# A change to a kernel

A Trainium2 kernel in raw Bass. Each change is traced through the code before it is run; then its result is given, and at the end why.

## The inputs

The reference program's inputs, by name, type and shape:

~~~text
x: float32 [128, 64, 128]
ctx_1024: float32 [128, 64, 128]
L0_xattn_sa_wq: float32 [128, 128]
L0_xattn_sa_bq: float32 [128]
L0_xattn_sa_wk: float32 [128, 128]
L0_xattn_sa_bk: float32 [128]
L0_xattn_sa_wv: float32 [128, 128]
L0_xattn_sa_bv: float32 [128]
L0_xattn_sa_wo: float32 [128, 128]
L0_xattn_sa_bo: float32 [128]
L0_xattn_ca_wq: float32 [128, 128]
L0_xattn_ca_bq: float32 [128]
L0_xattn_ca_wk: float32 [128, 128]
L0_xattn_ca_bk: float32 [128]
L0_xattn_ca_wv: float32 [128, 128]
L0_xattn_ca_bv: float32 [128]
L0_xattn_ca_wo: float32 [128, 128]
L0_xattn_ca_bo: float32 [128]
L0_xattn_ln1_g: float32 [128]
L0_xattn_ln1_b: float32 [128]
L0_xattn_ln2_g: float32 [128]
L0_xattn_ln2_b: float32 [128]
L0_xattn_ln3_g: float32 [128]
L0_xattn_ln3_b: float32 [128]
L0_xattn_router_w: float32 [128, 8]
L0_xattn_router_b: float32 [8]
L0_xattn_e_w1: float32 [8, 128, 512]
L0_xattn_e_b1: float32 [8, 512]
L0_xattn_e_w2: float32 [8, 512, 128]
L0_xattn_e_b2: float32 [8, 128]
L1_xattn_wq: float32 [128, 128]
L1_xattn_bq: float32 [128]
L1_xattn_wk: float32 [128, 128]
L1_xattn_bk: float32 [128]
L1_xattn_wv: float32 [128, 128]
L1_xattn_bv: float32 [128]
L1_xattn_wo: float32 [128, 128]
L1_xattn_bo: float32 [128]
L1_xattn_ln1_g: float32 [128]
L1_xattn_ln1_b: float32 [128]
L1_xattn_ln2_g: float32 [128]
L1_xattn_ln2_b: float32 [128]
L1_xattn_w1: float32 [128, 512]
L1_xattn_b1: float32 [512]
L1_xattn_w2: float32 [512, 128]
L1_xattn_b2: float32 [128]
~~~

## The kernel

This version passes the check below. Parts that the changes do not touch are left out, as marked.

~~~python
from contextlib import ExitStack
import concourse.bass as bass
from concourse import mybir
F32 = mybir.dt.float32
BF16 = mybir.dt.bfloat16
ALU = mybir.AluOpType
ACT = mybir.ActivationFunctionType
AX = mybir.AxisListType
P = 128
D = 128
NBATCH, SEQ = 128, 64
T = NBATCH * SEQ
# ... lines 13 to 16 left out
GP = GT // P
NG = T // GT
# ... lines 19 to 21 left out
SCALE = float(HD) ** -0.5
EPS = 1e-5
I32, U32 = mybir.dt.int32, mybir.dt.uint32
TT = T // P
TU = 8
# ... lines 27 to 32 stand in the diff
RT = 1024
RB = 4
MASKED = -1.0e30
def beyond(count, least):
    return not isinstance(count, int) or count > least
def before(count, end):
    return not isinstance(count, int) or count < end
# ... lines 40 to 43 left out
    def sb(self, name, shape, dt=F32):
        return self.ctx.enter_context(self.nc.sbuf_tensor(self.prefix + name, shape, dt))
    def ps(self, name, shape, dt=F32):
        return self.ctx.enter_context(self.nc.psum_tensor(self.prefix + name, shape, dt))
    def sem(self, name):
        self.sems.append(self.ctx.enter_context(self.nc.semaphore(self.prefix + name)))
        return self.sems[-1]
# ... lines 51 to 61 left out
def over_groups(eng, step, peeled=1, tail=1):
# ... lines 63 to 69 left out
class LayerNorm:
    def __init__(self, n, name, y, gain, shift, consts):
        self.y, self.gain, self.shift, self.consts = y, gain, shift, consts
        self.tick = n.sb(name + "_tick", [1, 1])
# ... lines 74 to 84 left out
        self.rstd_ready = n.sem(name + "_rstd_ready")
        self.nb_ready = n.sem(name + "_nb_ready")
# ... lines 87 to 89 left out
    def dve_statistics(self, dve, g, u, k, y_ready, count):
        dve.wait_ge(y_ready, count)
# ... lines 92 to 94 left out
    def dve_moments(self, dve, g, u, k):
        dve.wait_ge(self.stats_ready, g + 1)
        if beyond(k, 0):
            dve.wait_ge(self.nb_ready, g - 1)
# ... lines 99 to 102 left out
    def pool_rstd(self, pool, g, u, k):
# ... lines 104 to 107 left out
        pool.tensor_tensor(self.rstd[:, u, :], self.mv[:, u, :, 1], self.consts.eps[:, 0:GP],
                           ALU.add).then_inc(self.var_ready, 1)
        pool.wait_ge(self.var_ready, g + 1)
        pool.tensor_tensor(self.rstd[:, u, :], self.rstd[:, u, :], self.consts.minus_half[:, 0:GP],
                           ALU.pow).then_inc(self.rstd_ready, 1)
        pool.wait_ge(self.rstd_ready, g + 1)
        pool.tensor_tensor(self.nb[:, u, :], self.neg[:, u, :], self.rstd[:, u, :], ALU.mult).then_inc(
            self.nb_ready, 1)
    def act_scale(self, act, g, u, k):
        act.wait_ge(self.nb_ready, g + 1)
# ... lines 118 to 123 left out
    def pool_gain(self, pool, g, u, k, free):
# ... lines 125 to 127 left out
        pool.tensor_tensor(self.zg[:, u], self.z[:, u], gain, ALU.mult).then_inc(self.zg_ready, 1)
        pool.wait_ge(self.zg_ready, g + 1)
        free(g, u, k)
        pool.tensor_tensor(self.out[:, :, :], self.zg[:, u], shift, ALU.add).then_inc(self.out_ready, 1)
def load_constants(nc, n, c, w):
# ... lines 133 to 139 left out
    c.eps = n.sb("eps", [P, 3 * GP])
# ... lines 141 to 169 left out
    with nc.psum_tensor("bias_gain", [P, 3], F32) as bg, nc.Block() as block:
        @block.sync
        def _(sp):
            for name, t in c.mat.items():
                sp.dma_start(t[:, :], dram[name]).then_inc(ld, 16)
            for name, t in c.col.items():
                sp.dma_start(t[:, :], dram[name].rearrange("(p o) -> p o", o=1)).then_inc(ld, 16)
            for name, t in c.row.items():
                sp.dma_start(t[:, :], dram[name].rearrange("(o d) -> o d", o=1).broadcast_to([P, D])).then_inc(ld, 16)
            sp.dma_start(c.rw[:, :], dram["rw"]).then_inc(ld, 16)
            sp.dma_start(c.rb[:, :], dram["rb"].rearrange("(o d) -> o d", o=1).broadcast_to([P, E])).then_inc(ld, 16)
            sp.wait_ge(ld, 16 * nloads)
        @block.tensor
        def _(pe):
            pe.wait_ge(ld, 16 * nloads)
            for i, name in enumerate(("q", "k", "v")):
                mm = pe.matmul(bg[:, i:i + 1], c.mat["l1_w" + name][:, :], c.col["l1_ln1_b"][:, 0:1],
                               start=True, stop=True)
            mm.then_inc(shifted, 1)
        @block.gpsimd
        def _(pool):
            pool.memset(c.minus_half[:, :], -0.5)
            pool.memset(c.minus_one[:, :], -1.0)
            pool.memset(c.eps[:, :], EPS)
            pool.iota(c.rowi[:, :], [[0, 1]], base=0, channel_multiplier=1).then_inc(made, 1)
            pool.iota(c.coli[:, :], [[1, SEQ]], base=0, channel_multiplier=0).then_inc(made, 1)
            pool.iota(c.headi[:, :, :], [[1, H], [0, HD]], base=0, channel_multiplier=0).then_inc(made, 1)
            pool.memset(c.ident[:, :], 0.0).then_inc(made, 1)
            pool.wait_ge(made, 4)
            pool.affine_select(out=c.ident[:, :], in_=c.ident[:, :], compare_op=ALU.not_equal, fill=1.0, base=0,
                               pattern=[[-1, P]], channel_multiplier=1).then_inc(made, 1)
        @block.vector
        def _(dve):
# ... lines 203 to 237 left out
            for i, name in enumerate(("q", "k", "v")):
                bias = c.col["l1_b" + name]
                dve.tensor_tensor(bias[:, :], bias[:, :], bg[:, i:i + 1], ALU.add).then_inc(shifted, 1)
# ... lines 241 to 243 left out
def attention_phase(nc, c, tag, layer, q_src, kv_src, x_src, out_tok, out_tr, causal, gain, shift, store_y):
# ... lines 245 to 247 left out
    with ExitStack() as ctx:
# ... lines 249 to 287 left out
        xb_ready, y_ready = n.sem("xb_ready"), n.sem("y_ready")
# ... lines 289 to 292 left out
        with nc.Block() as block:
            @block.sync
            def _(sp):
                def load_q(g):
                    if beyond(g, 0):
                        sp.wait_ge(q_ready, g)
                    sp.dma_start(qx[:, :], q_src[:, bass.ts(g, GT)]).then_inc(in_q, 16)
                def load_k(g):
                    if beyond(g, 0):
                        sp.wait_ge(k_ready, g)
                    sp.dma_start(kx[:, :], kv_src[:, bass.ts(g, GT)]).then_inc(in_k, 16)
                def load_v(g):
                    if beyond(g, 0):
                        sp.wait_ge(v_ready, g)
                    sp.dma_start(vin[:, :], kv_src[:, bass.ts(g, GT)]).then_inc(in_v, 16)
                def load_x(g, u, k):
                    if beyond(k, 0):
                        sp.wait_ge(xb_ready, g - 1)
                    sp.dma_start(xr[:, u], x_v[bass.ds(g, 1)].rearrange("o p t d -> p (o t) d")).then_inc(in_x[u], 16)
                def store(g, u):
                    if store_y:
                        sp.wait_ge(y_ready, g + 1)
# ... lines 315 to 318 left out
                    sp.dma_start(tok_v[bass.ds(g, 1)].rearrange("o p t d -> p (o t) d"), src).then_inc(
                        tok_out[u], 16)
                    sp.wait_ge(xt_ready, g + 1)
                    sp.dma_start(out_tr[:, bass.ts(g, GT)], xt[:, u, :]).then_inc(tr_out[u], 16)
# ... lines 323 to 330 left out
                def step(g, u, k, first, last):
                    if before(g, NG - 2):
                        load_q(g + 2)
                        if before(g, NG - 3):
                            load_k(g + 3)
                    if not last:
                        load_v(g + 1)
                    if before(g, NG - 2):
                        load_x(g + 2, u, k + 1)
                    if beyond(k, 0):
                        store(g - 2, u)
# ... lines 342 to 348 left out
            def _(pe):
                def scores(g, h):
# ... lines 351 to 355 left out
                    for b in range(QB):
                        t = SEQ * (QB * h + b)
                        for r in range(4):
                            rows = slice(32 * r, 32 * r + 32)
# ... lines 360 to 362 left out
                    if causal:
                        for f in range(2):
                            for r in range(4):
                                rows = slice(32 * r, 32 * r + 32)
# ... lines 367 to 440 left out
                def step(g, last):
# ... lines 442 to 444 left out
                    if not last:
                        if beyond(g, 1):
                            pe.wait_ge(y_ready, g - 1)
# ... lines 448 to 465 left out
                    else:
                        pe.wait_ge(y_ready, g - 1)
# ... lines 468 to 488 left out
                pe.wait_ge(y_ready, NG - 1)
# ... lines 490 to 493 left out
                pe.wait_ge(y_ready, NG)
                turn_x(NG - 1)
            @block.scalar
            def _(act):
# ... lines 498 to 507 left out
                def copy_v(g):
# ... lines 509 to 511 left out
                    for j in range(2):
                        half = slice(64 * j, 64 * j + 64)
# ... lines 514 to 579 left out
            def _(dve):
# ... lines 581 to 596 left out
                def normalise(g, h, u, k):
# ... lines 598 to 602 left out
                    dve.tensor_tensor(ot[:, GT // 2 * h:GT // 2 * h + GT // 2], ps_o[:, GT // 2:GT], ov[:, h, :],
                                      ALU.mult).then_inc(ot_ready, 1)
                def residual(g, u, k):
# ... lines 606 to 609 left out
                    dve.tensor_tensor(y[:, u], ps_g[:, :].rearrange("p (t d) -> p t d", t=GP), xb[:, u],
                                      ALU.add).then_inc(y_ready, 1)
# ... lines 612 to 618 left out
                dve.tensor_tensor(bob[:, :], ps_g[:, 0:D], bo[:, :], ALU.add).then_inc(bob_ready, 1)
# ... lines 620 to 658 left out
            def _(pool):
                def mask_k(g, h, u):
# ... lines 661 to 665 left out
                    for j in range(2):
                        ins = pool.tensor_tensor(kb[:, j, cols], kt[:, u, cols],
                                                 c.side[:, 2 + j:3 + j].broadcast_to([P, GT // 2]), ALU.mult)
                    ins.then_inc(kb_ready, 1)
                def mask_q(g, h, u):
# ... lines 671 to 675 left out
                    for a in range(2):
                        ins = pool.tensor_tensor(qb[:, QB * h:QB * h + QB, a, :],
# ... lines 678 to 680 left out
                def spread(quad, h):
# ... lines 682 to 684 left out
                    pool.tensor_tensor(rcx[:, h], rc[:, h, None, :].broadcast_to([P, QB, SEQ]),
                                       c.own[:, :, None].broadcast_to([P, QB, SEQ]), ALU.mult).then_inc(rcx_ready, 1)
                def add_bias(g, u, k):
                    pool.wait_ge(in_x[u], 16 * (k + 1))
                    if beyond(k, 0):
                        pool.wait_ge(y_ready, g - 1)
                    pool.tensor_tensor(xb[:, u], xr[:, u], bob[:, None, :].broadcast_to([P, GP, D]),
                                       ALU.add).then_inc(xb_ready, 1)
# ... lines 693 to 701 left out
                def step(g, u, k, first, last):
                    if not first:
                        spread(g * 2 - 2, 0)
                    if beyond(k, 0):
                        ln.pool_rstd(pool, g - 2, u, k - 1)
                    if not last:
                        mask_q(g + 1, 0, 1 - u)
                        mask_q(g + 1, 1, 1 - u)
                        mask_k(g + 1, 1, 1 - u)
                    if beyond(k, 0):
                        ln.pool_gain(pool, g - 2, u, k - 1, out_free)
                    if not first:
                        spread(g * 2 - 1, 1)
                    add_bias(g, u, k)
                    if before(g, NG - 2):
                        mask_k(g + 2, 0, u)
# ... lines 718 to 725 left out
def route_phase(nc, c, r, tag, xt_src, experts):
    with ExitStack() as ctx:
        n = Names(nc, ctx, tag)
        rx = n.sb("rx", [P, RB, RT])
        ps_l = n.ps("ps_l", [P, TT, E])
        ps_rank = n.ps("ps_rank", [P, TT, E])
        ps_tot = n.ps("ps_tot", [P, TT, E])
        ps_tok = n.ps("ps_tok", [P, NT])
        w = {m: n.sb("w_" + m, [P, TT, E]) for m in ("lg", "sh", "ex", "p", "eq", "key", "m1", "rest", "m2", "both",
                                                     "slot")}
        v = {m: n.sb("v_" + m, [P, TT]) for m in ("mx", "sum", "inv", "p1", "k1", "p2", "k2", "dp", "ed", "den")}
        order = n.sb("order", [P, TT, E])
        tot = n.sb("tot", [P, E, TT])
        keep = n.sb("keep", [P, E, TT])
        above = n.sb("above", [P, E, TT])
        start = n.sb("start", [P, E, TT])
        ce = {m: n.sb("ce_" + m, [P, E]) for m in ("rows", "tiles", "end", "base", "one")}
        cei = n.sb("cei", [P, E], I32)
        sloti = n.sb("sloti", [P, 2, TT], I32)
        rowi = n.sb("rowi", [P, 2, 2, TT], I32)
        rowf = n.sb("rowf", [P, 2, 2, TT])
        slotf = n.sb("slotf", [P, 2, TT])
        tri = n.sb("tri", [P, P])
        ones = n.sb("ones", [P, P])
        numi = n.sb("numi", [P, NT], I32)
# ... lines 751 to 756 stand in the diff
        row_hot = n.sb("row_hot", [P, HOT, P])
        tile_hot = n.sb("tile_hot", [P, HOT, NT])
        in_r = [n.sem(f"in_r{i}") for i in range(RB)]
        lg_ready, made, chain, work_ready = n.sem("lg_ready"), n.sem("made"), n.sem("chain"), n.sem("work_ready")
        exp_done, both_ready, rank_ready = n.sem("exp_done"), n.sem("both_ready"), n.sem("rank_ready")
        hot_ready, hot_used = n.sem("hot_ready"), n.sem("hot_used")
        with nc.Block() as block:
            @block.sync
            def _(sp):
                def load(g, u):
                    if beyond(g, RB - 1):
                        sp.wait_ge(lg_ready, g - RB + 1)
                    sp.dma_start(rx[:, u, :], xt_src[:, bass.ts(g, RT)]).then_inc(in_r[u], 16)
                for u in range(RB):
                    load(u, u)
                with sp.Fori(1, T // RT // RB) as k:
                    for u in range(RB):
                        load(k * RB + u, u)
                sp.dma_start(r.experts[:, :, W1:W1 + FF], experts[0].rearrange("e p f -> p e f")).then_inc(
                    r.loaded, 16)
                sp.dma_start(r.experts[:, :, B1:B1 + FC], experts[1].rearrange("p (e c) -> p e c", e=E)).then_inc(
                    r.loaded, 16)
                for e in range(E):
                    sp.dma_start(r.experts[:, e, W2:W2 + FF].rearrange("p (c d) -> p c d", c=FC),
                                 experts[2][e].rearrange("(c p) d -> p c d", p=P)).then_inc(r.loaded, 16)
                sp.dma_start(r.experts[:, :, B2:B2 + D], experts[3].rearrange("(o e) d -> o e d", o=1).broadcast_to(
                    [P, E, D])).then_inc(r.loaded, 16)
            @block.tensor
            def _(pe):
# ... lines 786 to 799 left out
                def hot(m, s, first, last):
                    pe.wait_ge(hot_ready, m + 1)
                    pe.matmul(ps_tok[:, :], row_hot[:, s, :], tile_hot[:, s, :], start=first,
                              stop=last).then_inc(hot_used, 1)
# ... lines 804 to 811 left out
            def _(act):
                act.wait_ge(work_ready, 1)
                act.activation(w["ex"][:, :, :], w["sh"][:, :, :], ACT.Exp).then_inc(exp_done, 1)
                act.wait_ge(work_ready, 2)
                act.activation(v["ed"][:, :], v["dp"][:, :], ACT.Exp).then_inc(exp_done, 1)
            @block.vector
            def _(dve):
                steps = [0]
                def linked(ins):
                    steps[0] += 1
                    ins.then_inc(chain, 1)
                    dve.wait_ge(chain, steps[0])
# ... lines 824 to 830 left out
                dve.wait_ge(lg_ready, T // RT)
# ... lines 832 to 851 left out
                dve.tensor_tensor(w["both"][:, :, :], w["m1"][:, :, :], w["m2"][:, :, :], ALU.add).then_inc(
# ... lines 853 to 855 left out
                linked(dve.tensor_scalar(v["den"][:, :], v["ed"][:, :], 1.0, None, ALU.add))
                linked(dve.reciprocal(r.weight[:, 0, :], v["den"][:, :]))
                dve.tensor_tensor(r.weight[:, 1, :], v["ed"][:, :], r.weight[:, 0, :], ALU.mult)
                dve.wait_ge(rank_ready, 1)
                linked(dve.tensor_copy(tot[:, :, :], ps_tot[:, :, :].rearrange("p t e -> p e t")))
                linked(dve.tensor_tensor_scan(above[:, :, :].rearrange("p e t -> p (e t)"),
                                              keep[:, :, :].rearrange("p e t -> p (e t)"),
                                              tot[:, :, :].rearrange("p e t -> p (e t)"), 0.0, ALU.mult, ALU.add))
                linked(dve.tensor_scalar(ce["rows"][:, :], above[:, :, TT - 1], float(P - 1), None, ALU.add))
                linked(dve.tensor_copy(cei[:, :], ce["rows"][:, :]))
                linked(dve.tensor_scalar(cei[:, :], cei[:, :], 7, None, ALU.logical_shift_right))
                linked(dve.tensor_copy(ce["tiles"][:, :], cei[:, :]))
                linked(dve.tensor_tensor_scan(ce["end"][:, :], ce["one"][:, :], ce["tiles"][:, :], 0.0, ALU.mult,
                                              ALU.add))
                linked(dve.tensor_tensor(ce["base"][:, :], ce["end"][:, :], ce["tiles"][:, :], ALU.subtract))
                linked(dve.tensor_scalar(ce["base"][:, :], ce["base"][:, :], float(P), None, ALU.mult))
                linked(dve.tensor_tensor(start[:, :, :], above[:, :, :], tot[:, :, :], ALU.subtract))
                linked(dve.tensor_tensor(start[:, :, :], start[:, :, :],
                                         ce["base"][:, :, None].broadcast_to([P, E, TT]), ALU.add))
                linked(dve.tensor_tensor(w["slot"][:, :, :], ps_rank[:, :, :],
                                         start[:, :, :].rearrange("p e t -> p t e"), ALU.add))
                for choice, m_n in enumerate(("m1", "m2")):
# ... lines 878 to 884 stand in the diff
                tile_of = rowf[:, 0].rearrange("p c t -> p (c t)")
                row_of = rowf[:, 1].rearrange("p c t -> p (c t)")
                linked(dve.tensor_tensor(after[:, :, :], num[0:1, :, None].broadcast_to([1, NT, E]),
                                         ce["end"][0:1, None, :].broadcast_to([1, NT, E]), ALU.is_ge))
                linked(dve.tensor_reduce(expf[:, :], after[:, :, :], AX.X, ALU.add))
                linked(dve.tensor_scalar(expf[:, :], expf[:, :], float(E - 1), None, ALU.min))
                dve.tensor_copy(r.expert[:, :], expf[:, :])
                def hot(m, s, early):
                    if not early:
                        dve.wait_ge(hot_used, m - HOT + 1)
# ... lines 895 to 909 stand in the diff
                pool.wait_ge(made, 1)
                pool.iota(toki[:, :], [[P, TT]], base=0, channel_multiplier=1).then_inc(made, 1)
                pool.memset(ones[:, :], 1.0)
                pool.memset(ce["one"][:, :], 1.0)
                pool.memset(tri[:, :], 1.0)
                pool.memset(keep[:, :, :], 1.0).then_inc(made, 1)
                pool.wait_ge(made, 3)
                pool.memset(keep[:, :, 0:1], 0.0).then_inc(made, 1)
                pool.wait_ge(made, 4)
                pool.affine_select(out=tri[:, :], in_=tri[:, :], compare_op=ALU.is_gt, fill=0.0, base=0,
                                   pattern=[[1, P]], channel_multiplier=-1).then_inc(made, 1)
        n.clear()
def mlp_phase(nc, c, tag, xt_src, x_src, w1_dram, b1_dram, w2_dram, b2, out_tok):
    with ExitStack() as ctx:
# ... lines 924 to 937 left out
        y_out = [n.sem(f"y_out{i}") for i in range(2)]
        h_ready, hid_ready, o_ready = n.sem("h_ready"), n.sem("hid_ready"), n.sem("o_ready")
        used, xb_ready, y_ready = n.sem("hid_used"), n.sem("xb_ready"), n.sem("y_ready")
        x_v = x_src.rearrange("(g t p) d -> g p t d", t=GP, p=P)
        out_v = out_tok.rearrange("(g t p) d -> g p t d", t=GP, p=P)
        with nc.Block() as block:
            @block.sync
            def _(sp):
# ... lines 946 to 948 left out
                def load(g, u, k):
# ... lines 950 to 952 left out
                    sp.dma_start(xt[:, u, :], xt_src[:, bass.ts(g, GT)]).then_inc(in_t[u], 16)
                    sp.dma_start(xr[:, u], x_v[bass.ds(g, 1)].rearrange("o p t d -> p (o t) d")).then_inc(in_x[u], 16)
                def step(g, u, k, first, last):
                    if not first and not last:
                        load(g + 1, 1 - u, k if u == 0 else k + 1)
                    sp.wait_ge(y_ready, g + 1)
                    sp.dma_start(out_v[bass.ds(g, 1)].rearrange("o p t d -> p (o t) d"), y[:, u]).then_inc(
                        y_out[u], 16)
# ... lines 961 to 963 left out
                for u in range(2):
                    sp.wait_ge(y_out[u], 16 * (NG // 2))
            @block.tensor
            def _(pe):
# ... lines 968 to 976 left out
                def down(g, u, k, f):
                    m = g * FC + f
                    pe.wait_ge(hid_ready, m + 1)
                    if f == 0 and beyond(k, 0):
                        pe.wait_ge(y_ready, g - 1)
# ... lines 982 to 985 left out
                def step(g, u, k, first, last):
                    for f in range(FC):
                        if f < FC - 1:
                            up(g, u, k, f + 1)
                        elif not last:
                            up(g + 1, 1 - u, k if u == 0 else k + 1, 0)
                        down(g, u, k, f)
# ... lines 993 to 995 left out
            def _(act):
                act.wait_ge(ld, 48)
                def step(g, u, k, first, last):
                    for f in range(FC):
                        m = g * FC + f
                        act.wait_ge(h_ready, m + 1)
                        if beyond(m, 1):
                            act.wait_ge(used, m - 1)
                        act.activation(hid[:, f % 2, :], ps_h[f % 2][:, :], ACT.Gelu,
                                       bias=b1[:, f:f + 1]).then_inc(hid_ready, 1)
                over_groups(act, step)
            @block.vector
            def _(dve):
                def step(g, u, k, first, last):
                    dve.wait_ge(used, FC * (g + 1))
                    dve.wait_ge(xb_ready, g + 1)
                    if beyond(k, 0):
                        dve.wait_ge(y_out[u], 16 * k)
                    dve.tensor_tensor(y[:, u], ps_y[u][:, :, :], xb[:, u], ALU.add).then_inc(y_ready, 1)
                over_groups(dve, step)
            @block.gpsimd
            def _(pool):
                def step(g, u, k, first, last):
                    pool.wait_ge(in_x[u], 16 * (k + 1))
                    if beyond(k, 0):
                        pool.wait_ge(y_ready, g - 1)
                    pool.tensor_tensor(xb[:, u], xr[:, u], b2[:, None, :].broadcast_to([P, GP, D]),
                                       ALU.add).then_inc(xb_ready, 1)
                over_groups(pool, step)
        n.clear()
def over_tiles(eng, step):
    for s in range(TU):
        step(s, s, 0, True, False)
    with eng.Fori(1, NT // TU - 1) as q:
        for s in range(TU):
            step(q * TU + s, s, q, False, False)
    for s in range(TU):
        step(NT - TU + s, s, NT // TU - 1, False, True)
# ... lines 1034 to 1041 stand in the diff
        hb = n.sb("hb", [P, 2, FC, P])
        hg = n.sb("hg", [P, 2, FC, P])
        y = n.sb("y", [P, TU, D])
        ps_x = [n.ps(f"ps_x{i}", [P, P]) for i in range(2)]
        ps_h = [n.ps(f"ps_h{i}", [P, FC, P]) for i in range(HB)]
        ps_y = [n.ps(f"ps_y{i}", [P, D]) for i in range(2)]
        xg_in = [n.sem(f"xg_in{i}") for i in range(TU)]
        y_out = [n.sem(f"y_out{i}") for i in range(TU)]
        copied, turned, xt_ready, wt_ready = n.sem("copied"), n.sem("turned"), n.sem("xt_ready"), n.sem("wt_ready")
        h_ready, hb_ready, hg_ready = n.sem("h_ready"), n.sem("hb_ready"), n.sem("hg_ready")
        down_ready, y_ready = n.sem("down_ready"), n.sem("y_ready")
# ... lines 1053 to 1082 stand in the diff
                    pe.wait_ge(xg_in[s], 16 * (q + 1))
                    if beyond(i, 1):
                        pe.wait_ge(xt_ready, i - 1)
                    pe.transpose(ps_x[s % 2][:, :], xg[:, s, :], c.ident[:, :]).then_inc(turned, 1)
# ... lines 1087 to 1095 left out
                def down(i, s):
                    pe.wait_ge(hg_ready, i + 1)
                    if beyond(i, 1):
                        pe.wait_ge(y_ready, i - 1)
# ... lines 1100 to 1103 left out
                def step(i, s, q, first, last):
                    if inside(s, last, 3):
                        turn(i + 3, (s + 3) % TU, q + (s + 3) // TU)
                    if inside(s, last, 2):
                        up(i + 2, (s + 2) % TU)
                    down(i, s)
# ... lines 1110 to 1116 left out
            def _(act):
                def copy_x(i, s):
                    act.wait_ge(turned, i + 1)
                    if beyond(i, HB - 1):
                        act.wait_ge(h_ready, i - HB + 1)
                    act.activation(xt[:, s % HB, :], ps_x[s % 2][:, :], ACT.Copy).then_inc(xt_ready, 1)
                def step(i, s, q, first, last):
                    if inside(s, last, 3):
                        copy_x(i + 3, (s + 3) % TU)
                    act.wait_ge(hb_ready, i + 1)
                    if beyond(i, 1):
                        act.wait_ge(down_ready, i - 1)
                    act.activation(hg[:, s % 2], hb[:, s % 2], ACT.Gelu).then_inc(hg_ready, 1)
                for s in range(3):
                    copy_x(s, s)
                over_tiles(act, step)
            @block.vector
            def _(dve):
                def weights(i, s):
                    e = dve.value_load(r.expert[0:1, bass.ds(i, 1)], min_val=0, max_val=E - 1)
                    if beyond(i, HB - 1):
                        dve.wait_ge(y_ready, i - HB + 1)
                    dve.tensor_copy(wt[:, s % HB, None, :], r.experts[:, bass.ds(e, 1), :]).then_inc(wt_ready, 1)
                def bias_up(i, s):
# ... lines 1141 to 1144 left out
                    dve.tensor_tensor(hb[:, s % 2], ps_h[s % HB][:, :, :],
                                      wt[:, s % HB, B1:B1 + FC][:, :, None].broadcast_to([P, FC, P]), ALU.add).then_inc(hb_ready, 1)
                def bias_down(i, s, q):
                    dve.wait_ge(down_ready, i + 1)
                    if beyond(q, 0):
                        dve.wait_ge(y_out[s], 16 * q)
                    dve.tensor_tensor(y[:, s, :], ps_y[s % 2][:, :], wt[:, s % HB, B2:B2 + D],
                                      ALU.add).then_inc(y_ready, 1)
                def step(i, s, q, first, last):
                    if not first or s > 0:
                        bias_down(i - 1, (s - 1) % TU, q if s > 0 else q - 1)
                    if inside(s, last, 1):
                        bias_up(i + 1, (s + 1) % TU)
                    if inside(s, last, 3):
                        weights(i + 3, (s + 3) % TU)
# ... lines 1160 to 1163 left out
                over_tiles(dve, step)
                bias_down(NT - 1, TU - 1, NT // TU - 1)
        n.clear()
def combine_phase(nc, c, r, tag, x_src, rows, ctx_src, x3_out, z4t_out, ct_out):
    with ExitStack() as ctx:
        n = Names(nc, ctx, tag)
# ... lines 1170 to 1183 stand in the diff
        fac = n.sb("fac", [P, 3, 3 * GP])
        rstd = n.sb("rstd", [P, 2, 3 * GP])
        nb = n.sb("nb", [P, 2, 3 * GP])
        z3 = n.sb("z3", [P, 2, GP, D])
# ... lines 1188 to 1194 left out
        ps_c = [n.ps(f"ps_c{i}", [P, GT]) for i in range(2)]
        in_x = [n.sem(f"in_x{i}") for i in range(2)]
        in_c = [n.sem(f"in_c{i}") for i in range(2)]
        yg_in = [n.sem(f"yg_in{i}") for i in range(2)]
# ... lines 1199 to 1210 stand in the diff
        z4t_ready, zct_ready = n.sem("z4t_ready"), n.sem("zct_ready")
        def tokens(ap, g):
            return ap.rearrange("(g t p) d -> g p t d", t=GP, p=P)[bass.ds(g, 1)].rearrange("o p t d -> p (o t) d")
        def over_steps(eng, step):
# ... lines 1215 to 1217 left out
        with nc.Block() as block:
            @block.sync
            def _(sp):
                def load_x(g, u, k):
                    if beyond(k, 0):
# ... lines 1223 to 1228 stand in the diff
                    sp.dma_start(cx[:, u], tokens(ctx_src, g)).then_inc(in_c[u], 16)
                def step(g, u, k, first, last):
                    more = before(g, NG - 1) and not first
                    if more:
                        load_x(g + 1, 1 - u, k if u == 0 else k + 1)
                    if not first and before(g, NG + 1):
                        sp.wait_ge(x3_ready, g)
                        sp.dma_start(tokens(x3_out, g - 1), x3[:, 1 - u]).then_inc(x3_stored[1 - u], 16)
                    if more:
                        load_c(g + 1, 1 - u, k if u == 0 else k + 1)
                    if beyond(k, 0):
                        sp.wait_ge(z4t_ready, g - 1)
                        sp.dma_start(z4t_out[:, bass.ts(g - 2, GT)], z4t[:, u, :]).then_inc(z4_stored[u], 16)
                    if not first and before(g, NG + 1):
                        sp.wait_ge(zct_ready, g)
                        sp.dma_start(ct_out[:, bass.ts(g - 1, GT)], zct[:, 1 - u, :]).then_inc(zc_stored[1 - u], 16)
                for g in range(2):
                    load_x(g, g, 0)
                    load_c(g, g, 0)
                over_steps(sp, step)
                for u in range(2):
# ... lines 1250 to 1289 stand in the diff
                    if beyond(k, 0):
                        pe.wait_ge(z4_ready, g - 1)
                        if beyond(k, 1):
                            pe.wait_ge(z4t_ready, g - 3)
                        for t in range(GP):
                            tr = pe.transpose(ps_4[u][:, P * t:P * t + P], z4[:, u, t, :], c.ident[:, :])
                        tr.then_inc(t4_ready, 1)
                    if not first and before(g, NG + 1):
                        pe.wait_ge(zc_ready, g)
                        if beyond(g, 2):
                            pe.wait_ge(zct_ready, g - 2)
                        for t in range(GP):
                            tr = pe.transpose(ps_c[1 - u][:, P * t:P * t + P], zc[:, 1 - u, t, :], c.ident[:, :])
                        tr.then_inc(tc_ready, 1)
                over_steps(pe, step)
            @block.scalar
            def _(act):
# ... lines 1307 to 1311 left out
                def step(g, u, k, first, last):
                    kp = k if u == 1 else k - 1
                    if not first:
                        act.wait_ge(nb_ready, g)
# ... lines 1316 to 1338 left out
                    if before(g, NG + 1):
                        act.wait_ge(mv_ready, g + 1)
                        if beyond(k, 0):
                            act.wait_ge(rstd_ready, g - 1)
                        act.activation(std[:, u], mv[:, u, :, 1], ACT.Sqrt, bias=c.eps[:, 0:1]).then_inc(
                            std_ready, 1)
                over_steps(act, step)
            @block.vector
            def _(dve):
                def var_of(u):
                    return mv[:, u, :, 1]
                def gain_own(g, u):
                    dve.wait_ge(z3_ready, g + 1)
                    dve.tensor_tensor(zg3[:, u], z3[:, u], c.row["ln3_g"][:, None, :].broadcast_to([P, GP, D]),
                                      ALU.mult).then_inc(zg3_ready, 1)
                def shift_own(g, u, k):
# ... lines 1355 to 1358 left out
                    dve.tensor_tensor(x3[:, u], zg3[:, u], c.row["ln3_b"][:, None, :].broadcast_to([P, GP, D]),
                                      ALU.add).then_inc(x3_ready, 1)
                def step(g, u, k, first, last):
                    kp = k if u == 1 else k - 1
                    add = before(g, NG)
                    if not first:
                        dve.wait_ge(std_ready, g)
                        if beyond(g, 2):
# ... lines 1367 to 1373 stand in the diff
                            ins = dve.scalar_tensor_tensor(y1[:, u, t, :], yg[:, u, 0, t, :], wt[:, u, 0, t:t + 1],
                                                           xr[:, u, t, :], ALU.mult, ALU.add)
                            if t == GP - 1:
                                ins.then_inc(y1_ready, 1)
# ... lines 1378 to 1380 left out
                        if t == 0:
                            dve.scalar_tensor_tensor(fac[:, 0, :], var_of(1 - u), EPS, guess[:, :],
                                                     ALU.add, ALU.mult).then_inc(newton, 1)
                        elif t == 1:
                            dve.tensor_tensor(fac[:, 1, :], fac[:, 0, :], guess[:, :], ALU.mult).then_inc(newton, 1)
                        elif t == 2:
                            dve.tensor_scalar(fac[:, 2, :], fac[:, 1, :], -0.5, 1.5, ALU.mult, ALU.add).then_inc(
                                newton, 1)
                        else:
                            dve.tensor_tensor(rstd[:, 1 - u], guess[:, :], fac[:, 2, :], ALU.mult).then_inc(
                                rstd_ready, 1)
                    if not first:
                        dve.wait_ge(rstd_ready, g)
                        dve.scalar_tensor_tensor(nb[:, 1 - u], mv[:, 1 - u, :, 0], -1.0, rstd[:, 1 - u],
                                                 ALU.mult, ALU.mult).then_inc(nb_ready, 1)
                    if not before(g, NG + 1):
                        return
                    if add:
# ... lines 1399 to 1404 left out
                        for t in range(GP):
                            ins = dve.scalar_tensor_tensor(y[:, u, t, :], yg[:, u, 1, t, :], wt[:, u, 1, t:t + 1],
                                                           y1[:, u, t, :], ALU.mult, ALU.add)
                        ins.then_inc(y_ready, 1)
                    if not first:
                        gain_own(g - 1, 1 - u)
                    if add:
                        dve.wait_ge(y_ready, g + 1)
# ... lines 1413 to 1421 left out
                    dve.memset(tick[:, :], 0.0)
                    for which in range(3):
                        if (which == NEXT and first) or (which != NEXT and not add):
# ... lines 1425 to 1428 left out
                dve.memset(mv[:, 0, GP * NEXT:GP * NEXT + GP, :], 1.0).then_inc(set_up, 1)
                dve.wait_ge(set_up, 1)
                over_steps(dve, step)
        n.clear()
def build(nc, d, out):
    def scratch(name, shape):
        return nc.dram_tensor(name, shape, F32).ap()
    x1, x1t = scratch("x1", (T, D)), scratch("x1t", (D, T))
    x2, x2t = scratch("x2", (T, D)), scratch("x2t", (D, T))
# ... lines 1438 to 1452 stand in the diff
        attention_phase(nc, c, "sa_", "sa", d["xt"], d["xt"], d["x"], x1, x1t, True,
                        c.row["ln1_g"], c.row["ln1_b"], False)
        attention_phase(nc, c, "ca_", "ca", x1t, d["ctxt"], x1, x2, x2t, False,
                        c.row["ln2_g"], c.row["ln2_b"], False)
        route_phase(nc, c, r, "rt_", x2t, (d["e_w1"], d["e_b1"], d["e_w2"], d["e_b2"]))
        expert_phase(nc, c, r, "ex_", x2, rows)
        combine_phase(nc, c, r, "cb_", x2, rows, d["ctx"], x3, z3t, ctxzt)
# ... lines 1460 to 1494 left out
~~~

## The check

Each version is built for the chip and then run in the instruction-level simulator with its race detector on. The run must end, and the outputs must be finite and agree with the reference within bounds. A version can fail by a data race, a semaphore race, a deadlock, NaN or inf, wrong values, a read of memory that it has not written, or a refusal by the build. The simulator fills memory that was never written with NaN and refuses most reads of bytes that still belong to an earlier tile.

## Change 1, to the kernel above

~~~diff
--- before.py
+++ after.py
@@ -27,6 +27,7 @@
 NT = -(-(2 * T // P + E - 1) // TU) * TU
 HOT = 4
 HB = 4
+AHEAD = 5
 W1, B2 = 0, FF
 B1, W2 = FF + D, FF + D + FC
 W = W2 + FF
@@ -751,6 +752,8 @@
         num = n.sb("num", [P, NT])
         toki = n.sb("toki", [P, TT], I32)
         tok = n.sb("tok", [P, TT])
+        desti = n.sb("desti", [P, NT], I32)
+        fromf = n.sb("fromf", [P, NT])
         after = n.sb("after", [1, NT, E])
         expf = n.sb("expf", [1, NT])
         tok2 = n.sb("tok2", [P, 2 * TT])
@@ -878,7 +881,6 @@
                     linked(dve.tensor_tensor(w["eq"][:, :, :], w[m_n][:, :, :], w["slot"][:, :, :], ALU.mult))
                     linked(dve.tensor_reduce(slotf[:, choice, :], w["eq"][:, :, :], AX.X, ALU.add))
                 linked(dve.tensor_copy(sloti[:, :, :], slotf[:, :, :]))
-                dve.tensor_copy(r.slot[:, :, :], sloti[:, :, :])
                 dve.tensor_scalar(rowi[:, 0], sloti[:, :, :], 7, None, ALU.logical_shift_right)
                 linked(dve.tensor_scalar(rowi[:, 1], sloti[:, :, :], P - 1, None, ALU.bitwise_and))
                 linked(dve.tensor_copy(rowf[:, :, :, :], rowi[:, :, :, :]))
@@ -895,15 +897,21 @@
                     dve.tensor_scalar(row_hot[:, s, :], num[:, 0:P], row_of[:, bass.ds(m, 1)], None, ALU.is_equal)
                     return dve.tensor_scalar(tile_hot[:, s, :], num[:, :], tile_of[:, bass.ds(m, 1)],
                                              tok2[:, bass.ds(m, 1)], ALU.is_equal, ALU.mult).then_inc(hot_ready, 1)
-                linked(dve.tensor_copy(tok2[:, 0:TT], tok[:, :]))
-                linked(dve.tensor_copy(tok2[:, TT:2 * TT], tok[:, :]))
+                for choice in range(2):
+                    linked(dve.tensor_scalar(tok2[:, TT * choice:TT * choice + TT], tok[:, :],
+                                             float(T * choice + 1), None, ALU.add))
                 for s in range(HOT):
                     hot(s, s, True)
                 with dve.Fori(1, 2 * TT // HOT) as q:
                     for s in range(HOT):
                         hot(q * HOT + s, s, False)
                 dve.wait_ge(hot_used, 2 * TT)
-                dve.tensor_copy(r.token[:, :], ps_tok[:, :])
+                linked(dve.tensor_copy(desti[:, :], ps_tok[:, :]))
+                dve.tensor_copy(r.dest[:, :], desti[:, :])
+                linked(dve.tensor_scalar(fromf[:, :], ps_tok[:, :], float(T - 1), None, ALU.add))
+                linked(dve.tensor_copy(desti[:, :], fromf[:, :]))
+                linked(dve.tensor_scalar(desti[:, :], desti[:, :], T - 1, None, ALU.bitwise_and))
+                dve.tensor_copy(r.token[:, :], desti[:, :])
             @block.gpsimd
             def _(pool):
                 pool.iota(numi[:, :], [[1, NT]], base=0, channel_multiplier=0).then_inc(made, 1)
@@ -1034,8 +1042,9 @@
 def expert_phase(nc, c, r, tag, x_src, out_rows):
     with ExitStack() as ctx:
         n = Names(nc, ctx, tag)
-        ti = n.sb("ti", [P, TU], U32)
-        tick = n.sb("tick", [1, 1])
+        ti = n.sb("ti", [P, 2, TU], U32)
+        di = n.sb("di", [P, 2, TU], U32)
+        tick = n.sb("tick", [1, 2 * TU + 1])
         xg = n.sb("xg", [P, TU, D])
         xt = n.sb("xt", [P, HB, P])
         wt = n.sb("wt", [P, HB, W])
@@ -1053,30 +1062,54 @@
         def inside(s, last, ahead):
             return not last or s + ahead < TU
         with nc.Block() as block:
-            @block.sync
-            def _(sp):
-                def step(i, s, q, first, last):
-                    sp.wait_ge(y_ready, i + 1)
-                    sp.dma_start(out_rows[bass.ts(i, P), :], y[:, s, :]).then_inc(y_out[s], 16)
-                over_tiles(sp, step)
-                for s in range(TU):
-                    sp.wait_ge(y_out[s], 16 * (NT // TU))
             @block.gpsimd
             def _(pool):
-                def copy_number(i, s):
-                    pool.tensor_copy(ti[:, s:s + 1], r.token[:, bass.ds(i, 1)]).then_inc(copied, 1)
-                def step(i, s, q, first, last):
-                    if not first or s == TU - 1:
-                        pool.wait_ge(turned, i + 2 - TU)
-                    pool.wait_ge(copied, i + 1)
-                    pool.tensor_tensor(tick[:, :], c.eps[0:1, 0:1], c.eps[0:1, 0:1], ALU.add)
-                    if inside(s, last, 1):
-                        copy_number(i + 1, (s + 1) % TU)
+                def copy_numbers(q, half):
+                    pool.tensor_copy(ti[:, half, :], r.token[:, bass.ts(q, TU)])
+                    pool.tensor_copy(di[:, half, :], r.dest[:, bass.ts(q, TU)]).then_inc(copied, 1)
+                def tick_over(s):
+                    pool.tensor_tensor(tick[:, s:s + 1], c.eps[0:1, 0:1], c.eps[0:1, 0:1], ALU.add)
+                def gather(s, half):
                     pool.indirect_dma_start(
                         out=xg[:, s, :], out_offset=None, in_=x_src,
-                        in_offset=bass.IndirectOffsetOnAxis(ap=ti[:, s:s + 1], axis=0)).then_inc(xg_in[s], 16)
-                copy_number(0, 0)
-                over_tiles(pool, step)
+                        in_offset=bass.IndirectOffsetOnAxis(ap=ti[:, half, s:s + 1], axis=0)).then_inc(xg_in[s], 16)
+                def scatter(s, half):
+                    pool.indirect_dma_start(
+                        out=out_rows, out_offset=bass.IndirectOffsetOnAxis(ap=di[:, half, s:s + 1], axis=0),
+                        in_=y[:, s, :], in_offset=None).then_inc(y_out[s], 16)
+                def pass_over(q, half, last):
+                    for s in range(TU):
+                        i = q * TU + s
+                        ahead = (s + AHEAD) % TU
+                        following = s + AHEAD >= TU
+                        if not (following and last):
+                            if following or beyond(q, 0):
+                                pool.wait_ge(turned, i + AHEAD - TU + 1)
+                            if s + AHEAD == TU:
+                                pool.wait_ge(copied, q + 2)
+                        if s + AHEAD == TU - 1 and beyond(q, 0) and not last:
+                            for m in range(TU):
+                                pool.wait_ge(y_out[m], 16 * q)
+                        pool.wait_ge(y_ready, i + 1)
+                        tick_over(TU + s if last else s)
+                        if not (following and last):
+                            gather(ahead, 1 - half if following else half)
+                        scatter(s, half)
+                        if s + AHEAD == TU - 1 and not last:
+                            copy_numbers(q + 1, 1 - half)
+                copy_numbers(0, 0)
+                pool.wait_ge(copied, 1)
+                tick_over(2 * TU)
+                for s in range(AHEAD):
+                    gather(s, 0)
+                pass_over(0, 0, False)
+                with pool.Fori(0, (NT // TU - 3) // 2) as q2:
+                    for half in range(2):
+                        pass_over(q2 * 2 + 1 + half, 1 - half, False)
+                pass_over(NT // TU - 2, (NT // TU - 2) % 2, False)
+                pass_over(NT // TU - 1, (NT // TU - 1) % 2, True)
+                for s in range(TU):
+                    pool.wait_ge(y_out[s], 16 * (NT // TU))
             @block.tensor
             def _(pe):
                 def turn(i, s, q):
@@ -1170,14 +1203,12 @@
         OWN, NEXT, CTX = range(3)
         xr = n.sb("xr", [P, 2, GP, D])
         cx = n.sb("cx", [P, 2, GP, D])
-        sl = n.sb("sl", [P, 2, 2, GP], U32)
         wt = n.sb("wt", [P, 2, 2, GP])
         yg = n.sb("yg", [P, 2, 2, GP, D])
         y1 = n.sb("y1", [P, 2, GP, D])
         y = n.sb("y", [P, 2, GP, D])
         stats = n.sb("stats", [P, 2, 3, GP, 6])
         tick = n.sb("tick", [1, 1])
-        tick_pool = n.sb("tick_pool", [1, 1])
         mv = n.sb("mv", [P, 2, 3 * GP, 2])
         std = n.sb("std", [P, 2, 3 * GP])
         guess = n.sb("guess", [P, 3 * GP])
@@ -1199,12 +1230,11 @@
         x3_stored = [n.sem(f"x3_stored{i}") for i in range(2)]
         z4_stored = [n.sem(f"z4_stored{i}") for i in range(2)]
         zc_stored = [n.sem(f"zc_stored{i}") for i in range(2)]
-        copied, set_up = n.sem("copied"), n.sem("set_up")
+        set_up = n.sem("set_up")
         y1_ready, y_ready, stats_ready, mv_ready = n.sem("y1_ready"), n.sem("y_ready"), n.sem("stats_ready"), n.sem(
             "mv_ready")
         newton = n.sem("newton")
-        std_ready, rstd_ready, nb_ready, ticked = n.sem("std_ready"), n.sem("rstd_ready"), n.sem("nb_ready"), n.sem(
-            "ticked")
+        std_ready, rstd_ready, nb_ready = n.sem("std_ready"), n.sem("rstd_ready"), n.sem("nb_ready")
         z3_ready, zg3_ready, x3_ready = n.sem("z3_ready"), n.sem("zg3_ready"), n.sem("x3_ready")
         z4_ready, zc_ready = n.sem("z4_ready"), n.sem("zc_ready")
         t4_ready, tc_ready = n.sem("t4_ready"), n.sem("tc_ready")
@@ -1223,6 +1253,9 @@
                         sp.wait_ge(y_ready, g - 1)
                     sp.dma_start(wt[:, u], r.weight[:, :, bass.ts(g, GP)]).then_inc(in_x[u], 16)
                     sp.dma_start(xr[:, u], tokens(x_src, g)).then_inc(in_x[u], 16)
+                    for choice in range(2):
+                        sp.dma_start(yg[:, u, choice], tokens(rows[1 + T * choice:1 + T * choice + T, :], g)).then_inc(
+                            yg_in[u], 16)
                 def load_c(g, u, k):
                     if beyond(k, 0):
                         sp.wait_ge(zc_ready, g - 1)
@@ -1250,40 +1283,6 @@
                     sp.wait_ge(x3_stored[u], 16 * (NG // 2))
                     sp.wait_ge(z4_stored[u], 16 * (NG // 2))
                     sp.wait_ge(zc_stored[u], 16 * (NG // 2))
-            @block.gpsimd
-            def _(pool):
-                def copy_rows(g, u):
-                    pool.tensor_copy(sl[:, u], r.slot[:, :, bass.ts(g, GP)]).then_inc(copied, 1)
-                def fetch(g, u):
-                    for choice in range(2):
-                        for t in range(GP):
-                            pool.indirect_dma_start(
-                                out=yg[:, u, choice, t, :], out_offset=None, in_=rows,
-                                in_offset=bass.IndirectOffsetOnAxis(ap=sl[:, u, choice, t:t + 1], axis=0)).then_inc(
-                                    yg_in[u], 16)
-                def tick():
-                    pool.tensor_tensor(tick_pool[:, :], c.eps[0:1, 0:1], c.eps[0:1, 0:1], ALU.add).then_inc(ticked, 1)
-                def step(g, u, k, first, last):
-                    fetch(g + 1, 1 - u)
-                    if before(g, NG - 2):
-                        if not first:
-                            pool.wait_ge(ticked, 2 * g)
-                        pool.wait_ge(y_ready, g + 1)
-                        tick()
-                        copy_rows(g + 2, u)
-                        pool.wait_ge(ticked, 2 * g + 1)
-                        pool.wait_ge(copied, g + 3)
-                        tick()
-                copy_rows(0, 0)
-                copy_rows(1, 1)
-                pool.wait_ge(copied, 2)
-                fetch(0, 0)
-                for g in range(2):
-                    step(g, g, 0, g == 0, False)
-                with pool.Fori(1, NG // 2 - 1) as k:
-                    for u in range(2):
-                        step(k * 2 + u, u, k, False, False)
-                step(NG - 2, 0, NG // 2 - 1, False, True)
             @block.tensor
             def _(pe):
                 def step(g, u, k, first, last):
@@ -1367,7 +1366,7 @@
                             dve.wait_ge(zc_ready, g - 2)
                         dve.reciprocal(guess[:, :], std[:, 1 - u]).then_inc(newton, 1)
                     if add and before(g, NG + 1):
-                        dve.wait_ge(yg_in[u], 16 * 2 * GP * (k + 1))
+                        dve.wait_ge(yg_in[u], 32 * (k + 1))
                         dve.wait_ge(in_x[u], 32 * (k + 1))
                     for t in range(GP):
                         if add:
@@ -1438,15 +1437,15 @@
     x3, z3t = scratch("x3", (T, D)), scratch("z3t", (D, T))
     x4, x4t = scratch("x4", (T, D)), scratch("x4t", (D, T))
     ctxzt = scratch("ctxzt", (D, T))
-    rows = scratch("rows", (NT * P, D))
+    rows = scratch("rows", (2 * T + 1, D))
     with ExitStack() as ctx:
         n = Names(nc, ctx, "")
         c = Consts()
         load_constants(nc, n, c, d)
         r = Consts()
         r.weight = n.sb("weight", [P, 2, TT])
-        r.slot = n.sb("slot", [P, 2, TT], U32)
         r.token = n.sb("token", [P, NT], U32)
+        r.dest = n.sb("dest", [P, NT], U32)
         r.expert = n.sb("expert", [1, NT], I32)
         r.experts = n.sb("experts", [P, E, W])
         r.loaded = n.sem("experts_loaded")
~~~

### Trace

**Step 1. The hunks.**
- `AHEAD = 5`.
- Route: new `desti` (I32) and `fromf`, both [P, NT].
- The copy into `r.slot` is removed.
- `tok2` holds `tok + T*choice + 1`; `ps_tok` feeds `r.dest` and, masked, `r.token`.
- Expert: `ti`, `di` are [P, 2, TU]; `tick` is [1, 17].
- The SP store block goes; Pool gathers into `xg` and scatters `y` to `out_rows` through `di`. Semaphores: `copied`, `turned`, `y_ready`, `y_out`, `xg_in`.
- Combine: `sl`, `tick_pool`, `copied`, `ticked` go.
- SP loads `yg[:, u, choice]` with plain DMAs on `yg_in[u]`.
- Combine's Pool block goes.
- The DVE wait on `yg_in[u]` becomes `32 * (k + 1)`.
- `rows` is (2T+1, D); `r.dest` replaces `r.slot`.

**Step 2. Pass count.** T = 8192 and TT = 64. The definition of `E` is left out. For E from 2 to 9, NT = 136 and there are 17 passes. Pool runs pass 0 (half 0), then `Fori(0, 7)` gives passes 1 to 14 with halves 1, 0, 1, 0 and so on, then pass 15 (half 1) and pass 16 (half 0). All 17 are covered and half equals q % 2. An even pass count would skip one pass. The trace continues with NT = 136.

**Step 3. Route values.** A filled slot of `ps_tok` holds v = token + 1 (choice 0) or token + 8193 (choice 1), at most 16384, which fp32 holds exactly. A slot that no token selects sums only zeros, so v = 0. `(v + T - 1) & (T - 1)` gives, for v = 1: 8192 & 8191 = 0; for v = 8193: 16384 & 8191 = 0; for v = 0: 8191, a valid row of `x2`. So `r.dest` is unique on filled slots and 0 on every padding slot.

Is `desti` overwritten while the unlinked `tensor_copy(r.dest, desti)` reads it? The next instruction, `linked(dve.tensor_scalar(fromf...))`, is waited on before `desti` is rewritten, and the DVE queue is strict FIFO. The PSUM reads are on DVE after `wait_ge(hot_used, 2 * TT)`, with one PSUM input each, which is legal.

**Step 4. `ti` and `di`.** `copy_numbers(0, 0)` brings `copied` to 1, which is waited on before gathers 0 to 4. In pass q at s = 2, `copy_numbers(q + 1, 1 - half)` brings it to q + 2. At s = 3 `wait_ge(copied, q + 2)` precedes the first gather from `1 - half`. The increment sits on the `di` copy; GpSimd is FIFO per core and an instruction completes when all eight cores finish, so the `ti` copy is done too.

The half being overwritten was read by the tiles of pass q − 1. `wait_ge(y_out[m], 16 * q)` for all m covers their scatters, and those scatters follow their gathers through `xg_in`, `turned` and `y_ready`. In pass 0, half 1 is fresh. No index is read stale or overwritten early.

**Step 5. `xg` and `y` slots.** Step i gathers tile i + 5 into the slot of tile i − 3 and waits `turned >= i - 2`. At i = 3, tile 8 goes to slot 0 after `turned >= 1`. At i = 130 (pass 16, s = 2), tile 135 goes to slot 7 after `turned >= 128`, the transpose of tile 127. Steps 131 to 135 gather nothing. `scatter(s)` reads `y[:, s, :]` after `y_ready >= i + 1`, and `bias_down` rewrites it after `y_out[s] >= 16 * q`. Both slots are guarded on both sides.

**Step 6. `tick`.** Columns 0 to 2 of pass q precede the copy at s = 2, which is waited on at s = 3. Columns 3 to 7 are rewritten in pass q + 1 after that pass's `copied` wait. The last pass has no copy and uses columns 8 to 15; the prologue uses 16. Every rewrite of a column has a semaphore before it.

**Step 7. A cycle of waits?** Pool step i blocks on `y_ready >= i + 1`. `bias_down(i)` needs `down(i)`, which PE issues after `turn(i + 3)`, and gathers up to i + 4 were issued before step i. It also needs scatter i − 8, already issued. The `y_out` waits at s = 2 name only scatters of the previous pass. Each `y_out[s]` ends at 16 × 17 = 272, the final wait. A new scatter on `y_out[s]` follows DVE's wait for the previous full 16, so no wait is met by mixed increments. Progress holds from i = 0 to 135.

**Step 8. The scatter destination.** There are 136 × 128 = 17408 slots for 16384 rows, so 1024 slots carry destination 0. With E = 8 at most 135 tiles are used, so tile 135 is all padding. Tile 134 is either empty too or an expert's last tile, padded unless that count is a multiple of 128.

Does anything order `scatter(6)` (tile 134, `y_out[6]`) before `scatter(7)` (tile 135, `y_out[7]`)? Between them stand `wait_ge(y_ready, 136)` and `tick_over(15)`. `y_ready` 136 comes from `bias_down(135)`, whose DMA wait is `y_out[7] >= 256`, the scatter of tile 127. The first wait on tile 134's completion is the closing loop, after both scatters are issued.

The Trainium skill, "DMA: Bandwidth & Descriptors", states that descriptors on one queue start in order but an earlier one is not guaranteed to have finished writing, and that only the completion semaphore orders two DMAs. It also states that scatter indices must be unique within one DMA, since duplicates go out separately and one lands; tile 135 names row 0 128 times. Two DMAs therefore write the 512 bytes of `rows[0]` with no order between them. The removed SP store gave each tile its own `bass.ts(i, P)` rows. Row 0 is never read, so the values are unharmed, but the unordered pair of writes exists.

**Step 9. Combine.** `rows[1 + T*choice + token]` is written once per token and choice, and Pool's closing `y_out` waits precede the end of the expert block. `tokens(...)` puts token g·GT + t·P + p at partition p, which matches `toki = p + P*t` and `r.weight`. `yg[:, u]` is reloaded after `sp.wait_ge(y_ready, g - 1)`, which takes over the wait of the removed Pool block. Two DMAs per load give 32, 64, and so on, matching `32 * (k + 1)`. Nothing printed still waits on `copied` or `ticked`, and `r.slot` has no printed reader left.

**Step 10. Weighing.** Counts, slots, values and progress close on printed lines for NT = 136. One place stays open: the padding slots all scatter to `rows[0]` from DMAs on different `y_out` semaphores, with no completion wait between neighbours. The missing order does not depend on the schedule, only on two padded tiles lying a few tiles apart, which the tail of pass 16 almost surely provides. How a race detector accounts for the bytes of an indirect destination, the Trainium skill does not say; that leaves some room for a pass, as the outputs would be right. The forecast is a write-after-write data race on DRAM row 0 of `rows` in the expert phase.

Verdict before the run: it fails with a data race (chance of passing: 30 in 100).

### Result

The version failed with a data race.

~~~text
RaceCondition: Single-core race (core 0)
WRITE(rows) without proper synchronization with prior op WRITE(rows) that updates ex_y_out3 to 272, but this WRITE only waited on ex_y_out3 >= 256. Both are SDMA packets (numbered per (queue, engine) ring, over the whole run, in the order their producers registered them): prior is packets on SWDGE queue 0 (qPoolDynamic) engines 4,5,6,7,8,9,10,11,12,13,14,15 (#267 on engine 0); current is packets on SWDGE queue 0 (qPoolDynamic) engines 0,1,2,3,4,5,6,7,8,9,10,11,12,13,14,15 (#268 on engine 0): the two DMAs spray these bytes over their engines differently (or the simulator does not know which eng [cut]
Prior Instruction I-6973 :  PL DMACopy out=[dt.float32@rows_set:[[128, 16385], [1, 128]]] in=[dt.float32@ex_y_set+384:[[1024, 128], [1, 128]], dt.uint32@ex_di_set+3:[[16, 128], [1, 1]], R[Pool_last_index_6971]] queue=qPoolDynamic mode=Copy oob_is_err=True cce_op=AluOpType.bypass single_packet=False ant_dge_precooked=False  update:S[ex_y_out3]+=16
Current Instruction I-6978 :  PL DMACopy out=[dt.float32@rows_set:[[128, 16385], [1, 128]]] in=[dt.float32@ex_y_set+512:[[1024, 128], [1, 128]], dt.uint32@ex_di_set+4:[[16, 128], [1, 1]], R[Pool_last_index_6976]] queue=qPoolDynamic mode=Copy oob_is_err=True cce_op=AluOpType.bypass single_packet=False ant_dge_precooked=False  update:S[ex_y_out4]+=16
~~~

## Trying a fix

Step 8 found it. `ex_y_out3` at 272 is tile 131's scatter (I-6973); I-6978 is tile 132's on `ex_y_out4`, with only 256 waited on for tile 131. Both write padding to `rows[0]`. Separate padding destinations also remove repeats within one scatter, which a wait would leave.

~~~diff
--- before.py
+++ after.py
@@ -907,5 +907,9 @@
                         hot(q * HOT + s, s, False)
                 dve.wait_ge(hot_used, 2 * TT)
-                linked(dve.tensor_copy(desti[:, :], ps_tok[:, :]))
+                linked(dve.tensor_scalar(fromf[:, :], num[:, :], float(P), float(2 * T + 1), ALU.mult, ALU.add))
+                linked(dve.tensor_tensor(fromf[:, :], fromf[:, :], tok[:, 0:1].broadcast_to([P, NT]), ALU.add))
+                linked(dve.scalar_tensor_tensor(fromf[:, :], ps_tok[:, :], 0.0, fromf[:, :], ALU.is_equal, ALU.mult))
+                linked(dve.tensor_tensor(fromf[:, :], fromf[:, :], ps_tok[:, :], ALU.add))
+                linked(dve.tensor_copy(desti[:, :], fromf[:, :]))
                 dve.tensor_copy(r.dest[:, :], desti[:, :])
                 linked(dve.tensor_scalar(fromf[:, :], ps_tok[:, :], float(T - 1), None, ALU.add))
@@ -1438,5 +1442,5 @@
     x4, x4t = scratch("x4", (T, D)), scratch("x4t", (D, T))
     ctxzt = scratch("ctxzt", (D, T))
-    rows = scratch("rows", (2 * T + 1, D))
+    rows = scratch("rows", (2 * T + 1 + NT * P, D))
     with ExitStack() as ctx:
         n = Names(nc, ctx, "")
~~~

A padding slot in tile j, partition p now goes to row 16385 + 128j + p, while filled slots keep 1 to 16384. With NT = 136 the last row is 33792, inside the enlarged `rows`, and all values are exact in fp32. The new DVE steps are linked and read PSUM once each. Risks are the left-out filling of `tok`, likely the copy of `toki`, and a fault in the combine phase that the stop hid. A pass is likely. Chance of passing: 86 in 100.

The patched version passed the check.

The pass bears out the forecast: separate padding rows removed the conflict with no wait added, and nothing hidden appeared. It cures the fault; the patched version was not run on a chip. It costs 17408 more scratch rows and leaves row 0 unused. No run tested the removal of repeats alone. "read PSUM once each" is false: two of the five new lines read `ps_tok`. The contents of `tok` were a guess at left-out lines, marked likely.

## Why change 1 failed

The Trainium skill, "DMA: Bandwidth & Descriptors", gives the rule: only the completion semaphore orders one DMA's writes before another's; one ring does not order a later write after an earlier one, and nothing is ordered across engines. Before the change each tile's `bass.ts(i, P)` rows were its own, so the stores needed no order.

On a chip (not run) the writes are unordered, but combine reads from row 1, so outputs would be unharmed: only the checker objects.

The trace in hindsight. Step 8 decided it, and it holds. It worked tiles 134 and 135; the message names an earlier pair with the same missing wait. Steps 2 and 8 rested on the left-out `E`. The 272 shows at least 17 passes, and packets #267 and #268 follow each other on engine 0 with no gather between them, as only the last pass allows, so NT = 136, though E = 8 is not confirmed. Step 9's "written once per token and choice" rested on left-out routing lines; the patched version's right outputs agree with it. The doubt in step 10 is likely settled: both scatters name all 16385 rows, yet adjacent scatters of passes 0 to 15 raised nothing, and new index values alone, with a larger `rows`, brought the pass, so the detector appears to follow the index values.

To carry over. When a fixed-address store becomes an indirect scatter, work out the destination index of padding slots; if several DMAs send them to one dummy row, look for a wait on the earlier DMA's completion semaphore before the later one is issued, even when nothing reads that row.
